# A change to a kernel

A Trainium2 kernel in Tile for eight cores. Each change is traced through the code before it is run; then its result is given, and at the end why.

## The inputs

From the reference program:

~~~python
kernel_name = 'mk_adj_preln_d1_adj_r2_b0ef6a'
_drawn_inputs = setup_float32
def setup_float32(seed: int=0):
    np.random.seed(seed)
    _w = jnp.asarray
    def _rec_inputs():
        import jax
        import jax.numpy as jnp
        _gk = jax.random.key(0)
        x = 7.22e-05 + 1 * jax.random.normal(jax.random.fold_in(_gk, 1), (8, 1024, 512), jnp.float32)
        _a = jax.random.bernoulli(jax.random.fold_in(_gk, 2), 0.0078125, (8, 1024, 1024))
        _a = jnp.logical_or(_a, jnp.swapaxes(_a, -1, -2))
        _a = jnp.logical_or(_a, jnp.eye(1024, dtype=bool))
        _af = _a.astype(jnp.float32)
        _af = _af * jax.random.uniform(jax.random.fold_in(_gk, 3), (8, 1024, 1024), jnp.float32, 0.05, 4.42607)
        adj = _af
        return (x, adj)
    x, adj = _rec_inputs()
    def _L0_gnn_setup():
        import jax, jax.numpy as jnp
        import numpy as np
        NUM_HEADS = 16
        key = jax.random.key(0)
        ks = jax.random.split(key, 7)
        B, N, D = (16, 256, 512)
        return {'x': jax.random.normal(ks[0], (B, N, D), dtype=jnp.float32), 'spatial_encoding': jax.random.normal(ks[1], (B, N, N), dtype=jnp.float32), 'edge_encoding': jax.random.normal(ks[2], (B, N, N), dtype=jnp.float32), 'Wq': jax.random.normal(ks[3], (D, D), dtype=jnp.float32) * D ** (-0.5), 'Wk': jax.random.normal(ks[4], (D, D), dtype=jnp.float32) * D ** (-0.5), 'Wv': jax.random.normal(ks[5], (D, D), dtype=jnp.float32) * D ** (-0.5), 'Wo': jax.random.normal(ks[6], (D, D), dtype=jnp.float32) * D ** (-0.5)}
    _L0_gnn_all = _L0_gnn_setup()
    _L0_gnn_in = {k: v for k, v in _L0_gnn_all.items() if k in ('Wq', 'Wk', 'Wv', 'Wo')}
    del _L0_gnn_all
    return {'x': x, 'adj': adj, 'L0_gnn_Wq': _L0_gnn_in['Wq'], 'L0_gnn_Wk': _L0_gnn_in['Wk'], 'L0_gnn_Wv': _L0_gnn_in['Wv'], 'L0_gnn_Wo': _L0_gnn_in['Wo']}
def setup_float32(seed=0):
    import zlib
    import numpy as np
    out = dict(_drawn_inputs(seed))
    spreads = {}
    factors = {'L0_gnn_Wq': 3.005, 'L0_gnn_Wk': 2.957}
    for name, (base, spread) in spreads.items():
        noise = np.random.default_rng([zlib.crc32(name.encode()), seed]).standard_normal(out[name].shape)
        drawn = base * np.exp(spread * noise) if base else spread * noise
        out[name] = jnp.asarray(drawn.astype(out[name].dtype))
    for name, factor in factors.items():
        out[name] = (out[name] * factor).astype(out[name].dtype)
    return out
def setup_inputs():
    return {k: jnp.asarray(v).astype(jnp.bfloat16) for k, v in setup_float32(0).items()}
~~~

## The kernel

This version passes the check below.

~~~python
import concourse.bass as bass
import concourse.tile as tile
from concourse import mybir
from concourse.masks import make_identity
BF = mybir.dt.bfloat16
F32 = mybir.dt.float32
ALU = mybir.AluOpType
ACTF = mybir.ActivationFunctionType
AX = mybir.AxisListType
def input_shard_spec():
    core = ("core_a", "core_b", "hbm")
    return {"x": (core, None, None), "adj": (core, None, None)}
def kernel(tc, ins, outs):
    nc = tc.nc
    out = outs[0]
    x = ins["x"][0]
    adj = ins["adj"][0]
    Wq, Wk, Wv, Wo = (ins["L0_gnn_W" + c] for c in "qkvo")
    SCALE = 512.0 ** -0.5
    NCH, CW = 4, 256
    groups = [list(range(8))]
    with (
        tc.sbuf_pool(name="const", bufs=1) as cp,
        tc.sbuf_pool(name="work", bufs=2) as wp,
        tc.sbuf_pool(name="pbuf", bufs=10) as pp,
        tc.psum_pool(name="ring", bufs=3) as ring,
        tc.psum_pool(name="misc", bufs=2) as misc,
    ):
        ident = cp.tile([128, 128], BF, name="ident")
        make_identity(nc, ident[:])
        x_sb = cp.tile([128, 8, 512], BF, name="x_sb")
        w_sb = {n: cp.tile([128, 4, 512], BF, name="w_" + n) for n in "qkvo"}
        adj_sb = cp.tile([128, 8, 1024], BF, name="adj_sb")
        xr = x.rearrange("(b p) d -> p b d", p=128)
        adjr = adj.rearrange("(b p) m -> p b m", p=128)
        wr = {n: w[:, :].rearrange("(b p) k -> p b k", p=128) for n, w in zip("qkvo", (Wq, Wk, Wv, Wo))}
        for b in range(0, 8, 2):
            nc.sync.dma_start(out=x_sb[:, b:b + 2, :], in_=xr[:, b:b + 2, :])
        for n in "qk":
            nc.scalar.dma_start(out=w_sb[n][:, 0, :], in_=wr[n][:, 0, :])
        nc.scalar.dma_start(out=adj_sb[:, 0:2, :], in_=adjr[:, 0:2, :])
        nc.sync.dma_start(out=w_sb["v"][:], in_=wr["v"])
        for n in "qk":
            nc.sync.dma_start(out=w_sb[n][:, 1:4, :], in_=wr[n][:, 1:4, :])
        for c in range(1, 4):
            nc.sync.dma_start(out=adj_sb[:, 2 * c:2 * c + 2, :], in_=adjr[:, 2 * c:2 * c + 2, :])
        nc.sync.dma_start(out=w_sb["o"][:], in_=wr["o"])
        hT = cp.tile([128, 4, 1024], BF, name="hT")
        wT = {n: cp.tile([128, 4, 4, 128], BF, name="wT_" + n) for n in "qk"}
        wvT = cp.tile([128, 4, 512], BF, name="wvT")
        woT = cp.tile([128, 4, 512], BF, name="woT")
        qT = cp.tile([128, 4, 1024], BF, name="qT")
        kT = cp.tile([128, 4, 1024], BF, name="kT")
        v_sb = cp.tile([128, 8, 16, 33], BF, name="v_sb")
        nc.gpsimd.memset(v_sb[:], 1.0)
        def w_transpose(n, dblk, eng):
            ps = misc.tile([128, 4, 128], BF, name="ps", tag="misc")
            for kb in range(4):
                nc.tensor.transpose(ps[:, kb, :], w_sb[n][:, dblk, kb * 128:(kb + 1) * 128], ident[:])
            eng(wT[n][:, dblk], ps[:])
        def wv_transpose(eng):
            for db in range(4):
                ps = misc.tile([128, 4, 128], BF, name="ps", tag="misc")
                for kb in range(4):
                    nc.tensor.transpose(ps[:, kb, :], w_sb["v"][:, db, kb * 128:(kb + 1) * 128], ident[:])
                eng(wvT[:, :, db * 128:(db + 1) * 128], ps[:])
        def wo_transpose(eng):
            for jb in range(4):
                ps = misc.tile([128, 4, 128], BF, name="ps", tag="misc")
                for db in range(4):
                    nc.tensor.transpose(ps[:, db, :], w_sb["o"][:, jb, db * 128:(db + 1) * 128], ident[:])
                eng(woT[:, :, jb * 128:(jb + 1) * 128], ps[:])
        E = [None] * NCH
        def make_E(c):
            e = wp.tile([128, 8, CW], BF, name="E", tag="E")
            for half in range(2):
                ps = misc.tile([128, 4, CW], BF, name="ps", tag="misc")
                for mb in range(4):
                    m = half * 4 + mb
                    for nb in range(2):
                        nc.tensor.transpose(
                            ps[:, mb, nb * 128:(nb + 1) * 128],
                            adj_sb[:, 2 * c + nb, m * 128:(m + 1) * 128], ident[:])
                nc.scalar.activation(e[:, half * 4:half * 4 + 4, :], ps[:], ACTF.Exp, scale=2.0)
            E[c] = e
        def qk_proj(g, pool, tag):
            for dst, n, sc in ((qT, "q", SCALE), (kT, "k", None)):
                for half in range(2):
                    ps = pool.tile([128, 512], F32, name="ps", tag=tag)
                    for kb in range(4):
                        nc.tensor.matmul(ps[:], lhsT=wT[n][:, g, kb, :],
                                         rhs=hT[:, kb, half * 512:(half + 1) * 512],
                                         start=kb == 0, stop=kb == 3)
                    d = dst[:, g, half * 512:(half + 1) * 512]
                    if sc is None:
                        nc.vector.tensor_copy(d, ps[:])
                    else:
                        nc.vector.tensor_scalar_mul(d, ps[:], sc)
        def v_proj(m):
            ps = misc.tile([128, 512], F32, name="ps", tag="misc")
            for kb in range(4):
                nc.tensor.matmul(ps[:], lhsT=hT[:, kb, m * 128:(m + 1) * 128], rhs=wvT[:, kb, :],
                                 start=kb == 0, stop=kb == 3)
            nc.vector.tensor_copy(v_sb[:, m, :, 0:32], ps[:].rearrange("p (h d) -> p h d", d=32))
        make_w = nc.scalar.copy
        w_transpose("q", 0, make_w)
        w_transpose("k", 0, make_w)
        for hb in range(2):
            st = wp.tile([128, 4, 6], F32, name="st")
            mv = wp.tile([128, 4, 2], F32, name="mv")
            for b in range(4):
                nc.vector.bn_stats(st[:, b, :], x_sb[:, hb * 4 + b, :])
                nc.vector.bn_aggr(mv[:, b, :], st[:, b, :])
            ve = wp.tile([128, 4], F32, name="ve")
            nc.vector.tensor_scalar_add(ve[:], mv[:, :, 1], 1e-5)
            lnv = wp.tile([128, 4], F32, name="lnv")
            nc.scalar.activation(lnv[:], ve[:], ACTF.Ln)
            rstd = wp.tile([128, 4], F32, name="rstd")
            nc.scalar.activation(rstd[:], lnv[:], ACTF.Exp, scale=-0.5)
            for b in range(4):
                blk = hb * 4 + b
                hn = wp.tile([128, 512], BF, name="hn")
                nc.vector.tensor_scalar(hn[:], x_sb[:, blk, :], mv[:, b, 0:1], rstd[:, b:b + 1],
                                        op0=ALU.subtract, op1=ALU.mult)
                ps = misc.tile([128, 4, 128], BF, name="ps", tag="misc")
                for kb in range(4):
                    nc.tensor.transpose(ps[:, kb, :], hn[:, kb * 128:(kb + 1) * 128], ident[:])
                nc.vector.tensor_scalar_max(hT[:, :, blk * 128:(blk + 1) * 128], ps[:], 0.0)
        make_E(0)
        qk_proj(0, misc, "misc")
        every = [None] * NCH
        o_n = [None] * NCH
        oT = [None] * NCH
        def pv_unit(c, g, P):
            acc = misc.tile([128, 4, 2, 33], F32, name="acc", tag="misc")
            first = True
            for h in range(4):
                for nb in range(2):
                    for m in range(8):
                        nc.tensor.matmul(acc[:, h, nb, :],
                                         lhsT=P[m // 2][:, h, m % 2, nb * 128:(nb + 1) * 128],
                                         rhs=v_sb[:, m, 4 * g + h, :],
                                         start=first, stop=m == 7, skip_group_check=True)
                        first = False
            rc = wp.tile([128, 4, 2, 1], F32, name="rc")
            nc.vector.reciprocal(rc[:], acc[:, :, :, 32:33])
            on = wp.tile([128, 2, 4, 32], BF, name="on")
            nc.vector.tensor_tensor(on[:].rearrange("p nb h d -> p h nb d"), acc[:, :, :, 0:32],
                                    rc[:].broadcast_to([128, 4, 2, 32]), op=ALU.mult)
            ps = misc.tile([128, 2, 128], BF, name="ps", tag="misc")
            for nb in range(2):
                nc.tensor.transpose(ps[:, nb, :], on[:, nb].rearrange("p h d -> p (h d)"), ident[:])
            if g == 0:
                oT[c] = wp.tile([128, 4, 2, 128], BF, name="oT", tag="oT")
            nc.vector.tensor_copy(oT[c][:, g], ps[:])
        def out_unit(c):
            mine = wp.tile([128, 2, 512], BF, name="mine", tag="mine")
            for nb in range(2):
                ps = misc.tile([128, 512], F32, name="ps", tag="misc")
                for g in range(4):
                    nc.tensor.matmul(ps[:], lhsT=oT[c][:, g, nb, :], rhs=woT[:, g, :],
                                     start=g == 0, stop=g == 3)
                nc.vector.tensor_tensor(mine[:, nb, :], ps[:], x_sb[:, 2 * c + nb, :], op=ALU.add)
            ev = wp.tile([128, 8, 1024], BF, name="every", tag="every")
            with tc.collective(replica_groups=groups, shared_outs=[ev[:]], sems=1) as cc:
                inc = cc.remote_dma_broadcast_einops(ev[:], mine[:].rearrange("p a b -> p (a b)"),
                                                     remote_sem=cc.sems[0],
                                                     repeat="R p f -> S p R f")
                cc.wait_inc(cc.sems[0], inc, acquire=[ev[:]])
            for nb in range(2):
                n0 = c * CW + nb * 128
                nc.sync.dma_start(out=out[:, n0:n0 + 128, :].rearrange("r p d -> p r d"),
                                  in_=ev[:].rearrange("p r (a d) -> p r a d", a=2)[:, :, nb, :])
        prev = None
        for c in range(NCH):
            for g in range(4):
                P = []
                for mp in range(4):
                    ex = pp.tile([128, 4, 2, CW], BF, name="ex", tag="ex")
                    for hp in range(2):
                        sc = ring.tile([128, 2, 2, CW], F32, name="sc", tag="sc")
                        for mi in range(2):
                            m = 2 * mp + mi
                            for hh in range(2):
                                h = 2 * hp + hh
                                nc.tensor.matmul(sc[:, hh, mi, :],
                                                 lhsT=kT[32 * h:32 * h + 32, g, m * 128:(m + 1) * 128],
                                                 rhs=qT[32 * h:32 * h + 32, g, c * CW:(c + 1) * CW],
                                                 start=True, stop=True, skip_group_check=True)
                        nc.scalar.activation(ex[:, 2 * hp:2 * hp + 2], sc[:], ACTF.Exp)
                    nc.vector.tensor_tensor(
                        ex[:], ex[:],
                        E[c][:, 2 * mp:2 * mp + 2, :].unsqueeze(1).broadcast_to([128, 4, 2, CW]),
                        op=ALU.mult)
                    P.append(ex)
                if c == 0 and g == 0:
                    wv_transpose(nc.vector.tensor_copy)
                    for m in range(8):
                        v_proj(m)
                if c == 0 and g < 3:
                    w_transpose("q", g + 1, nc.vector.tensor_copy)
                    w_transpose("k", g + 1, nc.vector.tensor_copy)
                    qk_proj(g + 1, misc, "misc")
                if c == 0 and g == 3:
                    wo_transpose(nc.vector.tensor_copy)
                if g == 2 and c < NCH - 1:
                    make_E(c + 1)
                if prev is not None:
                    pv_unit(*prev)
                    if prev[1] == 3:
                        out_unit(prev[0])
                prev = (c, g, P)
        pv_unit(*prev)
        out_unit(NCH - 1)
~~~

## The check

Each version is built for the chip and then run in the instruction-level simulator with its race detector on. The run must end, and the outputs must be finite and agree with the reference within bounds. A version can fail by a data race, a semaphore race, a deadlock, NaN or inf, wrong values, a read of memory that it has not written, or a refusal by the build. The simulator fills memory that was never written with NaN and refuses most reads of bytes that still belong to an earlier tile. Tile gives a tile its slot at its first write; tiles of one tag take their slots in the order in which the code first writes them, while other ready work may be reordered; a deadlock over slots is found when the kernel is built.

## Change 1, to the kernel above

~~~diff
--- before.py
+++ after.py
@@ -1,3 +1,4 @@
+from collections import deque
 import concourse.bass as bass
 import concourse.tile as tile
 from concourse import mybir
@@ -6,10 +7,10 @@
 F32 = mybir.dt.float32
 ALU = mybir.AluOpType
 ACTF = mybir.ActivationFunctionType
-AX = mybir.AxisListType
 def input_shard_spec():
     core = ("core_a", "core_b", "hbm")
     return {"x": (core, None, None), "adj": (core, None, None)}
+WIDTHS = [256, 256, 256, 128, 128]
 def kernel(tc, ins, outs):
     nc = tc.nc
     out = outs[0]
@@ -17,34 +18,42 @@
     adj = ins["adj"][0]
     Wq, Wk, Wv, Wo = (ins["L0_gnn_W" + c] for c in "qkvo")
     SCALE = 512.0 ** -0.5
-    NCH, CW = 4, 256
     groups = [list(range(8))]
+    starts = [sum(WIDTHS[:i]) for i in range(len(WIDTHS))]
+    NCH = len(WIDTHS)
     with (
         tc.sbuf_pool(name="const", bufs=1) as cp,
         tc.sbuf_pool(name="work", bufs=2) as wp,
-        tc.sbuf_pool(name="pbuf", bufs=10) as pp,
+        tc.sbuf_pool(name="pbuf", bufs=15) as pp,
         tc.psum_pool(name="ring", bufs=3) as ring,
         tc.psum_pool(name="misc", bufs=2) as misc,
     ):
-        ident = cp.tile([128, 128], BF, name="ident")
-        make_identity(nc, ident[:])
+        nc.scalar.preload_act_table_set("natural_log_exp_and_others")
         x_sb = cp.tile([128, 8, 512], BF, name="x_sb")
         w_sb = {n: cp.tile([128, 4, 512], BF, name="w_" + n) for n in "qkvo"}
         adj_sb = cp.tile([128, 8, 1024], BF, name="adj_sb")
         xr = x.rearrange("(b p) d -> p b d", p=128)
         adjr = adj.rearrange("(b p) m -> p b m", p=128)
         wr = {n: w[:, :].rearrange("(b p) k -> p b k", p=128) for n, w in zip("qkvo", (Wq, Wk, Wv, Wo))}
-        for b in range(0, 8, 2):
-            nc.sync.dma_start(out=x_sb[:, b:b + 2, :], in_=xr[:, b:b + 2, :])
-        for n in "qk":
-            nc.scalar.dma_start(out=w_sb[n][:, 0, :], in_=wr[n][:, 0, :])
-        nc.scalar.dma_start(out=adj_sb[:, 0:2, :], in_=adjr[:, 0:2, :])
+        nc.sync.dma_start(out=x_sb[:, 0:2, :], in_=xr[:, 0:2, :])
+        nc.scalar.dma_start(out=w_sb["k"][:, 0, :], in_=wr["k"][:, 0, :])
+        nc.sync.dma_start(out=x_sb[:, 2:4, :], in_=xr[:, 2:4, :])
+        nc.scalar.dma_start(out=w_sb["q"][:, 0, :], in_=wr["q"][:, 0, :])
+        nc.sync.dma_start(out=adj_sb[:, 0:2, :], in_=adjr[:, 0:2, :])
+        nc.sync.dma_start(out=x_sb[:, 4:6, :], in_=xr[:, 4:6, :])
+        nc.sync.dma_start(out=x_sb[:, 6:8, :], in_=xr[:, 6:8, :])
+        for n in "kq":
+            nc.sync.dma_start(out=w_sb[n][:, 1:4, :], in_=wr[n][:, 1:4, :])
         nc.sync.dma_start(out=w_sb["v"][:], in_=wr["v"])
-        for n in "qk":
-            nc.sync.dma_start(out=w_sb[n][:, 1:4, :], in_=wr[n][:, 1:4, :])
         for c in range(1, 4):
             nc.sync.dma_start(out=adj_sb[:, 2 * c:2 * c + 2, :], in_=adjr[:, 2 * c:2 * c + 2, :])
         nc.sync.dma_start(out=w_sb["o"][:], in_=wr["o"])
+        ident = cp.tile([128, 128], BF, name="ident")
+        make_identity(nc, ident[:])
+        epst = cp.tile([128, 1], F32, name="epst")
+        nc.vector.memset(epst[:], 1e-5)
+        warm = cp.tile([128, 512], BF, name="warm")
+        nc.vector.memset(warm[:], 0.0)
         hT = cp.tile([128, 4, 1024], BF, name="hT")
         wT = {n: cp.tile([128, 4, 4, 128], BF, name="wT_" + n) for n in "qk"}
         wvT = cp.tile([128, 4, 512], BF, name="wvT")
@@ -53,162 +62,228 @@
         kT = cp.tile([128, 4, 1024], BF, name="kT")
         v_sb = cp.tile([128, 8, 16, 33], BF, name="v_sb")
         nc.gpsimd.memset(v_sb[:], 1.0)
+        wps = ring.tile([128, 512], F32, name="wps", tag="sc")
+        for i in range(10):
+            nc.tensor.matmul(wps[:], lhsT=warm[:, 0:128], rhs=warm[:], start=True, stop=True)
         def w_transpose(n, dblk, eng):
             ps = misc.tile([128, 4, 128], BF, name="ps", tag="misc")
             for kb in range(4):
                 nc.tensor.transpose(ps[:, kb, :], w_sb[n][:, dblk, kb * 128:(kb + 1) * 128], ident[:])
             eng(wT[n][:, dblk], ps[:])
-        def wv_transpose(eng):
+        def wv_transpose(db):
+            ps = misc.tile([128, 4, 128], BF, name="ps", tag="misc")
+            for kb in range(4):
+                nc.tensor.transpose(ps[:, kb, :], w_sb["v"][:, db, kb * 128:(kb + 1) * 128], ident[:])
+            nc.vector.tensor_copy(wvT[:, :, db * 128:(db + 1) * 128], ps[:])
+        def wo_transpose(jb):
+            ps = misc.tile([128, 4, 128], BF, name="ps", tag="misc")
             for db in range(4):
-                ps = misc.tile([128, 4, 128], BF, name="ps", tag="misc")
-                for kb in range(4):
-                    nc.tensor.transpose(ps[:, kb, :], w_sb["v"][:, db, kb * 128:(kb + 1) * 128], ident[:])
-                eng(wvT[:, :, db * 128:(db + 1) * 128], ps[:])
-        def wo_transpose(eng):
-            for jb in range(4):
-                ps = misc.tile([128, 4, 128], BF, name="ps", tag="misc")
-                for db in range(4):
-                    nc.tensor.transpose(ps[:, db, :], w_sb["o"][:, jb, db * 128:(db + 1) * 128], ident[:])
-                eng(woT[:, :, jb * 128:(jb + 1) * 128], ps[:])
+                nc.tensor.transpose(ps[:, db, :], w_sb["o"][:, jb, db * 128:(db + 1) * 128], ident[:])
+            nc.vector.tensor_copy(woT[:, :, jb * 128:(jb + 1) * 128], ps[:])
         E = [None] * NCH
         def make_E(c):
-            e = wp.tile([128, 8, CW], BF, name="E", tag="E")
-            for half in range(2):
-                ps = misc.tile([128, 4, CW], BF, name="ps", tag="misc")
-                for mb in range(4):
-                    m = half * 4 + mb
-                    for nb in range(2):
-                        nc.tensor.transpose(
-                            ps[:, mb, nb * 128:(nb + 1) * 128],
-                            adj_sb[:, 2 * c + nb, m * 128:(m + 1) * 128], ident[:])
-                nc.scalar.activation(e[:, half * 4:half * 4 + 4, :], ps[:], ACTF.Exp, scale=2.0)
+            w = WIDTHS[c]
+            e = wp.tile([128, 8, w], BF, name="E", tag="E")
+            ps = ring.tile([128, 8, w], BF, name="eps", tag="sc")
+            for m in range(8):
+                for nb in range(w // 128):
+                    nc.tensor.transpose(ps[:, m, nb * 128:(nb + 1) * 128],
+                                        adj_sb[:, starts[c] // 128 + nb, m * 128:(m + 1) * 128], ident[:])
+            nc.scalar.activation(e[:], ps[:], ACTF.Exp, scale=2.0)
             E[c] = e
-        def qk_proj(g, pool, tag):
-            for dst, n, sc in ((qT, "q", SCALE), (kT, "k", None)):
-                for half in range(2):
-                    ps = pool.tile([128, 512], F32, name="ps", tag=tag)
-                    for kb in range(4):
-                        nc.tensor.matmul(ps[:], lhsT=wT[n][:, g, kb, :],
-                                         rhs=hT[:, kb, half * 512:(half + 1) * 512],
-                                         start=kb == 0, stop=kb == 3)
-                    d = dst[:, g, half * 512:(half + 1) * 512]
-                    if sc is None:
-                        nc.vector.tensor_copy(d, ps[:])
-                    else:
-                        nc.vector.tensor_scalar_mul(d, ps[:], sc)
+        def k_proj(g, c0, w, eng):
+            ps = misc.tile([128, w], F32, name="ps", tag="misc")
+            for kb in range(4):
+                nc.tensor.matmul(ps[:], lhsT=wT["k"][:, g, kb, :], rhs=hT[:, kb, c0:c0 + w],
+                                 start=kb == 0, stop=kb == 3)
+            eng(kT[:, g, c0:c0 + w], ps[:])
+        def q_proj(g, c0, w):
+            ps = misc.tile([128, w], F32, name="ps", tag="misc")
+            for kb in range(4):
+                nc.tensor.matmul(ps[:], lhsT=wT["q"][:, g, kb, :], rhs=hT[:, kb, c0:c0 + w],
+                                 start=kb == 0, stop=kb == 3)
+            nc.vector.tensor_scalar_mul(qT[:, g, c0:c0 + w], ps[:], SCALE)
         def v_proj(m):
             ps = misc.tile([128, 512], F32, name="ps", tag="misc")
             for kb in range(4):
                 nc.tensor.matmul(ps[:], lhsT=hT[:, kb, m * 128:(m + 1) * 128], rhs=wvT[:, kb, :],
                                  start=kb == 0, stop=kb == 3)
             nc.vector.tensor_copy(v_sb[:, m, :, 0:32], ps[:].rearrange("p (h d) -> p h d", d=32))
-        make_w = nc.scalar.copy
-        w_transpose("q", 0, make_w)
-        w_transpose("k", 0, make_w)
-        for hb in range(2):
-            st = wp.tile([128, 4, 6], F32, name="st")
-            mv = wp.tile([128, 4, 2], F32, name="mv")
-            for b in range(4):
-                nc.vector.bn_stats(st[:, b, :], x_sb[:, hb * 4 + b, :])
+        def ln_pair(bp):
+            st = wp.tile([128, 2, 6], F32, name="st")
+            mv = wp.tile([128, 2, 2], F32, name="mv")
+            for b in range(2):
+                nc.vector.bn_stats(st[:, b, :], x_sb[:, 2 * bp + b, :])
+            for b in range(2):
                 nc.vector.bn_aggr(mv[:, b, :], st[:, b, :])
-            ve = wp.tile([128, 4], F32, name="ve")
-            nc.vector.tensor_scalar_add(ve[:], mv[:, :, 1], 1e-5)
-            lnv = wp.tile([128, 4], F32, name="lnv")
-            nc.scalar.activation(lnv[:], ve[:], ACTF.Ln)
-            rstd = wp.tile([128, 4], F32, name="rstd")
+            lnv = wp.tile([128, 2], F32, name="lnv")
+            nc.scalar.activation(lnv[:], mv[:, :, 1], ACTF.Ln, bias=epst[:])
+            rstd = wp.tile([128, 2], F32, name="rstd")
             nc.scalar.activation(rstd[:], lnv[:], ACTF.Exp, scale=-0.5)
-            for b in range(4):
-                blk = hb * 4 + b
+            ps = misc.tile([128, 4, 256], BF, name="ps", tag="misc")
+            for b in range(2):
                 hn = wp.tile([128, 512], BF, name="hn")
-                nc.vector.tensor_scalar(hn[:], x_sb[:, blk, :], mv[:, b, 0:1], rstd[:, b:b + 1],
+                nc.vector.tensor_scalar(hn[:], x_sb[:, 2 * bp + b, :], mv[:, b, 0:1], rstd[:, b:b + 1],
                                         op0=ALU.subtract, op1=ALU.mult)
-                ps = misc.tile([128, 4, 128], BF, name="ps", tag="misc")
                 for kb in range(4):
-                    nc.tensor.transpose(ps[:, kb, :], hn[:, kb * 128:(kb + 1) * 128], ident[:])
-                nc.vector.tensor_scalar_max(hT[:, :, blk * 128:(blk + 1) * 128], ps[:], 0.0)
-        make_E(0)
-        qk_proj(0, misc, "misc")
-        every = [None] * NCH
-        o_n = [None] * NCH
+                    nc.tensor.transpose(ps[:, kb, b * 128:(b + 1) * 128], hn[:, kb * 128:(kb + 1) * 128], ident[:])
+            nc.scalar.activation(hT[:, :, bp * 256:(bp + 1) * 256], ps[:], ACTF.Relu)
         oT = [None] * NCH
-        def pv_unit(c, g, P):
-            acc = misc.tile([128, 4, 2, 33], F32, name="acc", tag="misc")
-            first = True
+        class PV:
+            def __init__(self, c, g, P):
+                self.c, self.g, self.P, self.first = c, g, P, True
+                self.nbk = WIDTHS[c] // 128
+                self.mpb = 512 // WIDTHS[c]
+            def mm(self, hs, ms):
+                if self.first:
+                    self.acc = misc.tile([128, 4, self.nbk, 33], F32, name="acc", tag="misc")
+                for h in hs:
+                    for nb in range(self.nbk):
+                        for m in ms:
+                            nc.tensor.matmul(self.acc[:, h, nb, :],
+                                             lhsT=self.P[m // self.mpb][:, h, m % self.mpb, nb * 128:(nb + 1) * 128],
+                                             rhs=v_sb[:, m, 4 * self.g + h, :],
+                                             start=self.first, stop=m == 7, skip_group_check=True)
+                            self.first = False
+            def fin(self):
+                c, g, acc, nbk = self.c, self.g, self.acc, self.nbk
+                rc = wp.tile([128, 4, nbk, 1], F32, name="rc")
+                nc.vector.reciprocal(rc[:], acc[:, :, :, 32:33])
+                on = wp.tile([128, nbk, 4, 32], BF, name="on")
+                nc.vector.tensor_tensor(on[:].rearrange("p nb h d -> p h nb d"), acc[:, :, :, 0:32],
+                                        rc[:].broadcast_to([128, 4, nbk, 32]), op=ALU.mult)
+                ps = misc.tile([128, nbk, 128], BF, name="ps", tag="misc")
+                for nb in range(nbk):
+                    nc.tensor.transpose(ps[:, nb, :], on[:, nb].rearrange("p h d -> p (h d)"), ident[:])
+                if g == 0:
+                    oT[c] = wp.tile([128, 4, nbk, 128], BF, name="oT", tag="oT")
+                nc.vector.tensor_copy(oT[c][:, g], ps[:])
+        outps = {}
+        def out_mm(c, nb, gs):
+            if 0 in gs:
+                outps[c, nb] = misc.tile([128, 512], F32, name="ops", tag="misc")
+            for g in gs:
+                nc.tensor.matmul(outps[c, nb][:], lhsT=oT[c][:, g, nb, :], rhs=woT[:, g, :],
+                                 start=g == 0, stop=g == 3)
+        mine = {}
+        def out_fin(c, nb):
+            if nb == 0:
+                mine[c] = wp.tile([128, WIDTHS[c] // 128, 512], BF, name="mine", tag="mine")
+            nc.vector.tensor_tensor(mine[c][:, nb, :], outps[c, nb][:], x_sb[:, starts[c] // 128 + nb, :], op=ALU.add)
+        def send(c):
+            nbk = WIDTHS[c] // 128
+            ev = wp.tile([128, 8, nbk * 512], BF, name="every", tag="every")
+            with tc.collective(replica_groups=groups, shared_outs=[ev[:]], sems=1) as cc:
+                inc = cc.remote_dma_broadcast_einops(ev[:], mine[c][:].rearrange("p a b -> p (a b)"),
+                                                     remote_sem=cc.sems[0], repeat="R p f -> S p R f")
+                cc.wait_inc(cc.sems[0], inc, acquire=[ev[:]])
+            for nb in range(nbk):
+                n0 = starts[c] + nb * 128
+                nc.sync.dma_start(out=out[:, n0:n0 + 128, :].rearrange("r p d -> p r d"),
+                                  in_=ev[:].rearrange("p r (a d) -> p r a d", a=nbk)[:, :, nb, :])
+        bg = deque()
+        done = set()
+        def add(cost, fn, tag=None):
+            bg.append((cost, fn, tag))
+        def run_bg(budget):
+            while bg and budget > 0:
+                cost, fn, tag = bg.popleft()
+                fn()
+                done.add(tag)
+                budget -= cost
+            return budget
+        def force(tag):
+            while tag not in done:
+                cost, fn, t = bg.popleft()
+                fn()
+                done.add(t)
+        def add_out(c):
+            for nb in range(WIDTHS[c] // 128):
+                add(1.0, lambda nb=nb: (out_mm(c, nb, range(4)), out_fin(c, nb)))
+            add(0.0, lambda: send(c))
+        def add_pv(pv):
             for h in range(4):
-                for nb in range(2):
-                    for m in range(8):
-                        nc.tensor.matmul(acc[:, h, nb, :],
-                                         lhsT=P[m // 2][:, h, m % 2, nb * 128:(nb + 1) * 128],
-                                         rhs=v_sb[:, m, 4 * g + h, :],
-                                         start=first, stop=m == 7, skip_group_check=True)
-                        first = False
-            rc = wp.tile([128, 4, 2, 1], F32, name="rc")
-            nc.vector.reciprocal(rc[:], acc[:, :, :, 32:33])
-            on = wp.tile([128, 2, 4, 32], BF, name="on")
-            nc.vector.tensor_tensor(on[:].rearrange("p nb h d -> p h nb d"), acc[:, :, :, 0:32],
-                                    rc[:].broadcast_to([128, 4, 2, 32]), op=ALU.mult)
-            ps = misc.tile([128, 2, 128], BF, name="ps", tag="misc")
-            for nb in range(2):
-                nc.tensor.transpose(ps[:, nb, :], on[:, nb].rearrange("p h d -> p (h d)"), ident[:])
-            if g == 0:
-                oT[c] = wp.tile([128, 4, 2, 128], BF, name="oT", tag="oT")
-            nc.vector.tensor_copy(oT[c][:, g], ps[:])
-        def out_unit(c):
-            mine = wp.tile([128, 2, 512], BF, name="mine", tag="mine")
-            for nb in range(2):
-                ps = misc.tile([128, 512], F32, name="ps", tag="misc")
-                for g in range(4):
-                    nc.tensor.matmul(ps[:], lhsT=oT[c][:, g, nb, :], rhs=woT[:, g, :],
-                                     start=g == 0, stop=g == 3)
-                nc.vector.tensor_tensor(mine[:, nb, :], ps[:], x_sb[:, 2 * c + nb, :], op=ALU.add)
-            ev = wp.tile([128, 8, 1024], BF, name="every", tag="every")
-            with tc.collective(replica_groups=groups, shared_outs=[ev[:]], sems=1) as cc:
-                inc = cc.remote_dma_broadcast_einops(ev[:], mine[:].rearrange("p a b -> p (a b)"),
-                                                     remote_sem=cc.sems[0],
-                                                     repeat="R p f -> S p R f")
-                cc.wait_inc(cc.sems[0], inc, acquire=[ev[:]])
-            for nb in range(2):
-                n0 = c * CW + nb * 128
-                nc.sync.dma_start(out=out[:, n0:n0 + 128, :].rearrange("r p d -> p r d"),
-                                  in_=ev[:].rearrange("p r (a d) -> p r a d", a=2)[:, :, nb, :])
-        prev = None
+                add(0.22 * pv.nbk, lambda h=h: pv.mm([h], range(8)))
+            add(0.3, pv.fin)
+            if pv.g == 3:
+                add_out(pv.c)
+        carry = 0.0
+        cpy = nc.vector.tensor_copy
+        w_transpose("k", 0, nc.scalar.copy)
+        w_transpose("q", 0, nc.scalar.copy)
+        for g in range(1, 4):
+            add(0.3, lambda g=g: w_transpose("k", g, cpy))
+            add(0.3, lambda g=g: w_transpose("q", g, cpy))
+            add(1.05, lambda g=g: k_proj(g, 0, 512, cpy))
+            add(1.05, lambda g=g: k_proj(g, 512, 512, cpy))
+            add(0.5, lambda g=g: q_proj(g, 0, WIDTHS[0]), ("q", 0, g))
+            if g == 1:
+                for db in range(4):
+                    add(0.3, lambda db=db: wv_transpose(db))
+            for m in range(3 * (g - 1), min(8, 3 * g)):
+                add(1.05, lambda m=m: v_proj(m))
+        for jb in range(4):
+            add(0.3, lambda jb=jb: wo_transpose(jb))
         for c in range(NCH):
+            w = WIDTHS[c]
+            mpb = 512 // w
+            last_c = c == NCH - 1
             for g in range(4):
+                last = last_c and g == 3
+                if c + g > 0:
+                    force(("q", c, g))
+                if g == 1 and not last_c:
+                    add(1.0, lambda c=c: make_E(c + 1), ("E", c + 1))
+                if g == 2 and not last_c:
+                    for gg in range(4):
+                        add(0.25 * WIDTHS[c + 1] / 128,
+                            lambda c=c, gg=gg: q_proj(gg, starts[c + 1], WIDTHS[c + 1]), ("q", c + 1, gg))
+                if g == 0 and c > 0:
+                    force(("E", c))
                 P = []
-                for mp in range(4):
-                    ex = pp.tile([128, 4, 2, CW], BF, name="ex", tag="ex")
+                pv = PV(c, g, P)
+                if last:
+                    while bg:
+                        run_bg(100)
+                    out_mm(c, 0, [0, 1, 2])
+                for mp in range(8 // mpb):
+                    if c == 0 and g == 0:
+                        ln_pair(mp)
+                        k_proj(0, mp * 256, 256, nc.vector.tensor_copy)
+                        if mp == 0:
+                            q_proj(0, 0, WIDTHS[0])
+                            make_E(0)
+                    ex = pp.tile([128, 4, mpb, w], BF, name="ex", tag="ex")
                     for hp in range(2):
-                        sc = ring.tile([128, 2, 2, CW], F32, name="sc", tag="sc")
-                        for mi in range(2):
-                            m = 2 * mp + mi
+                        sc = ring.tile([128, 2, mpb, w], F32, name="sc", tag="sc")
+                        for mi in range(mpb):
+                            m = mpb * mp + mi
                             for hh in range(2):
                                 h = 2 * hp + hh
                                 nc.tensor.matmul(sc[:, hh, mi, :],
                                                  lhsT=kT[32 * h:32 * h + 32, g, m * 128:(m + 1) * 128],
-                                                 rhs=qT[32 * h:32 * h + 32, g, c * CW:(c + 1) * CW],
+                                                 rhs=qT[32 * h:32 * h + 32, g, starts[c]:starts[c] + w],
                                                  start=True, stop=True, skip_group_check=True)
                         nc.scalar.activation(ex[:, 2 * hp:2 * hp + 2], sc[:], ACTF.Exp)
-                    nc.vector.tensor_tensor(
-                        ex[:], ex[:],
-                        E[c][:, 2 * mp:2 * mp + 2, :].unsqueeze(1).broadcast_to([128, 4, 2, CW]),
-                        op=ALU.mult)
+                        if last:
+                            nc.vector.tensor_tensor(
+                                ex[:, 2 * hp:2 * hp + 2], ex[:, 2 * hp:2 * hp + 2],
+                                E[c][:, mpb * mp:mpb * (mp + 1), :].unsqueeze(1).broadcast_to([128, 2, mpb, w]),
+                                op=ALU.mult)
+                    if not last:
+                        nc.vector.tensor_tensor(
+                            ex[:], ex[:],
+                            E[c][:, mpb * mp:mpb * (mp + 1), :].unsqueeze(1).broadcast_to([128, 4, mpb, w]),
+                            op=ALU.mult)
                     P.append(ex)
-                if c == 0 and g == 0:
-                    wv_transpose(nc.vector.tensor_copy)
-                    for m in range(8):
-                        v_proj(m)
-                if c == 0 and g < 3:
-                    w_transpose("q", g + 1, nc.vector.tensor_copy)
-                    w_transpose("k", g + 1, nc.vector.tensor_copy)
-                    qk_proj(g + 1, misc, "misc")
-                if c == 0 and g == 3:
-                    wo_transpose(nc.vector.tensor_copy)
-                if g == 2 and c < NCH - 1:
-                    make_E(c + 1)
-                if prev is not None:
-                    pv_unit(*prev)
-                    if prev[1] == 3:
-                        out_unit(prev[0])
-                prev = (c, g, P)
-        pv_unit(*prev)
-        out_unit(NCH - 1)
+                    if last:
+                        pv.mm(range(4), range(mp * mpb, (mp + 1) * mpb))
+                    elif c + g > 0 or mp == 3:
+                        carry = run_bg(carry + 1.3)
+                        carry = min(carry, 0.0)
+                if not last:
+                    add_pv(pv)
+        pv.fin()
+        out_mm(NCH - 1, 0, [3])
+        out_fin(NCH - 1, 0)
+        send(NCH - 1)
~~~

### Trace

1. Diff in order.
 - Hunks 1 and 2 add `deque`, drop `AX`, set `WIDTHS = [256, 256, 256, 128, 128]`.
 - `starts` becomes 0, 256, 512, 768, 896 and `NCH` becomes 5.
 - Pool `pbuf` goes from 10 to 15 slots.
 - A table preload is added, DMAs are reordered, and `epst`, `warm` and ten matmuls into `wps` (tag `sc`) are added.
 - `make_E` uses one ring tile. Projections are split by columns. `ln_pair` works on two blocks and applies Relu on ScalarE.
 - `PV`, `out_mm`, `out_fin` and `send` replace the units. A queue `bg` with `run_bg` and `force` decides emission order. The last group has its own path.

2. Input coverage. `x_sb` gets 0:2, 2:4, 4:6, 6:8. `adj_sb` gets 0:2, then c=1..3 gives 2:8. `w_sb` k and q get block 0, then 1:4; v and o are whole. Each byte is loaded once.

3. SBUF. Const in bytes: ident 256, x 8192, weights 16384, adj 16384, epst 32, warm 1024, hT 8192, wT 8192, wvT and woT 8192, qT and kT 16384, v_sb 8448; total 91680. Work, per slot: E 4096, small statistics about 192, hn 1024, on 512, oT 2048, mine 2048, every 16384; about 26304, doubled 52608. `pbuf` is 15 x 4096 = 61440. The sum is about 205728 against about 208 KiB, so about 7 KiB stays free.

4. PSUM. `sc` is 2 x mpb x w x 4 with mpb*w = 512, so 4096 bytes, two banks, three slots: six banks. `eps` at w=256 is 8 x 256 x 2 = 4096. The misc tiles: `[128,4,256]` BF is 2048, `[128,512]` F32 is 2048, acc is at most 1056. Two more banks give eight.

5. Do different row tiles share a bank? The Trainium skill's PSUM page warns of a collision there. `sc[:, hh, mi, :]` has an hh stride of 2048 bytes at both widths (2x256x4, 4x128x4). Head 2hp stays in the first bank and head 2hp+1 in the second; the next hp takes another tile. No bank sees two row tiles.

6. New operands. `activation(lnv, mv[:, :, 1], Ln, bias=epst[:])` takes a [128,1] F32 SBUF bias, written by `nc.vector.memset(epst[:], 1e-5)` before any `ln_pair`. Relu reads bf16 PSUM and writes bf16 SBUF, which ScalarE may do; it is a filler function of every table set. `warm` is written before the matmuls; `wps` is never read and only frees its slot.

7. First group, c=0 g=0. Trip mp=0: `ln_pair(0)` writes hT 0:256, `k_proj(0, 0, 256)` and `q_proj(0, 0, 256)` follow, then `make_E(0)` from adj blocks 0 and 1. Scores m=0,1 read kT 0:256. Middle trip mp=2: hT and kT 512:768 before m=4,5. Last mp=3: 768:1024 before m=6,7. `run_bg` runs only after mp=3, so `k_proj(1, 512, 512, cpy)` sees a complete hT.

8. Are queued producers traced before their readers? For g=1, `force(("q", 0, 1))` pops both weight transposes, both k projections, then q. For c=1, the q items are queued at c=0 g=2 and E1 at c=0 g=1; `force(("q", c, g))` and `force(("E", c))` drain FIFO until both exist. wv and v items precede every PV, and wo transposes precede every `out_mm`. Every tag forced has been added, so no empty pop. The lambdas bind g, m, c and gg by default arguments; `pv` and the c of `add_out` are parameters.

9. Does lag in `bg` outrun 15 ex slots? Costs ahead of pv(0,0) are 3 x 3.2 + 1.2 + 8.4 + 1.2 = 20.4. Following carry: g0 executes 1.65; g1 reaches 8.15; g2 reaches 16.6; g3 reaches 20.4 at mp=2. At g3 mp=3 the sixteenth ex is traced, and only after it come heads 0 to 2 of pv(0,0); head 3 comes in `force(("q", 1, 0))`. So the sixteenth ex needs ex 0's slot, whose reader stands later in the code.

10. Is that a cycle? The blocked instruction is an Exp on ScalarE, with its DVE multiply. pv(0,0) needs P 0..3 (complete), v_sb (complete) and a misc slot, freed by DVE copies that do not involve the blocked ex. Its matmuls need no ring slot. Scores of ex 15 take two ring slots and `eps` of E1 may take the third. Since ready work may be placed ahead of a blocked first write, pv(0,0) runs, ex 0..3 are released, and ex 15..18 proceed. pv(0,1), which frees the next four, is traced in the same force. The wait is a stall without a cycle, though it depends on that reordering.

11. Later backlog. At c=1 the new work per group is 4 x 0.44 + 0.3 = 2.06 plus projections and output, against 5.2 of budget, so the lag shrinks. With w=128 a group has two trips, 2.6 budget and 2 ex tiles; the costs are 4 x 0.22 + 0.3 = 1.18. The demand stays bounded.

12. Accumulation in acc. Only h=0, nb=0, m=0 has `start`; it clears the bank's bits. Other heads find bits clear and overwrite, then add. Ordinary items split by head only, and the acc tile has its own bank. In the last group, trip 0 covers m 0..3 for all heads and trip 1 m 4..7, with `self.first` False by then, so sums continue.

13. Misc slots at the end. The drained `bg` leaves both free. `out_mm(c, 0, [0, 1, 2])` holds one and acc takes the other. `pv.fin()` needs a third tile `ps`, while `outps` waits for g=3, which needs `ps`. Slots come from the free pool: acc's last reader is the `on` multiply, before the transpose that first writes `ps`, so acc's slot frees. `oT[4]` g 0..2 were written by the drained items. No cycle.

14. Rotating work tiles. E(c+1) reuses E(c-1), whose multiplies were traced earlier. oT, mine and every reuse two chunks back, after their readers. For w=128 E slices are 0:4 and 4:8, `P[m // 4]` has entries 0 and 1, and `m % 4` fits.

15. Output. Rows 0..255, 256..511, 512..767, 768..895, 896..1023 are covered; the residual uses x blocks 6 and 7 for the last two. At nbk=1 `a=1` matches `[128,8,512]`. Each send waits with `acquire=[ev[:]]` before the stores.

16. Weighing. No certain fault appears. The riskiest new accesses are the sixteenth ex write, closed by `force(("q", c, g))` tracing the remaining PV head plus reordering, and the third misc tile in `fin`, closed by the `on` multiply being acc's last reader. The forecast is a pass; what remains is chiefly a slot deadlock at build.

Verdict before the run: it passes the check (chance of passing: 83 in 100).

### Result

The version passed the check.

## Why change 1 passed

A near version read memory that it had not written, or went out of bounds:

~~~text
concourse.bass_interp.WorkerFailure: Worker process crashed during simulation: 1 (exit code 1), 2 (exit code 1), 3 (exit code 1), 4 (exit code 1), 5 (exit code 1), 6 (exit code 1), 7 (exit code 1), 8 (exit code 1)
Worker 1 raised RuntimeError: Attempt to read data for sbuf tensor hT_139 (id: 15) accessed memory that's partially uninitialized
(The other workers' errors are in this exception's `raised`, and on stderr.)
~~~

From that version to this one:

~~~diff
--- before.py
+++ after.py
@@ -279,5 +279,5 @@
                     if last:
                         pv.mm(range(4), range(mp * mpb, (mp + 1) * mpb))
-                    else:
+                    elif c + g > 0 or mp == 3:
                         carry = run_bg(carry + 1.3)
                         carry = min(carry, 0.0)
~~~

The easiest place to break is the first group, where `hT` and the queued projections are written into the code side by side. `ln_pair(mp)` fills only 256 columns of `hT` per trip, while the queue holds `k_proj(g, 0, 512, cpy)` and `k_proj(g, 512, 512, cpy)`. Dependencies follow the order in which the code traces accesses, so a read traced before its writer gets no edge to it.

The line `elif c + g > 0 or mp == 3:` holds the queue back until `ln_pair(3)` has been traced. The first drain then finds all 1024 columns written.

The near version had a plain `else:`. At mp=0 its budget is 1.3. The two weight transposes take 0.6, and 0.7 remains, so `k_proj(1, 0, 512, cpy)` is popped. It reads `hT[:, kb, 0:512]` when only columns 0 to 255 have a writer. The message says that a read of `hT_139` met memory "that's partially uninitialized". It names the tensor but not the instruction, so this first read is the likely one. At mp=1 the budget 0.95 would also pop `k_proj(1, 512, 512, cpy)`, whose columns have no writer yet.

The deciding rule comes from the checker: a matmul's read of never-written memory is refused.

On a chip. No chip run of this version is shown, and a pass in the simulator leaves that open.

The trace in hindsight. The forecast was right. Step 7 decided it: it notes that `run_bg` "runs only after mp=3" and that `k_proj(1, 512, 512, cpy)` then sees a complete `hT`. It did not follow `k_proj(1, 0, 512, cpy)`, the first read to break without the guard, and step 16 ranks other accesses as riskiest.

Step 5 is false in "No bank sees two row tiles": with three slots and alternating hp, a slot used for heads 0 and 1 can next serve heads 2 and 3. Only within one live tile does each bank keep to one row tile; the Exp reading that tile separates the uses.

Step 8 is false in what `force(("q", 0, 1))` pops. The drain after mp=3 has already run both weight transposes and `k_proj(1, 0, 512, cpy)`, the 1.65 of step 9, so the force pops only `k_proj(1, 512, 512, cpy)` and the q projection. The order of producers and readers is unaffected.

The costs in step 9 (20.4; 1.65, 8.15, 16.6) and the SBUF sum 205728 recount correctly. The pass settles that the sixteenth `ex` and the third misc tile cause no build deadlock.

To carry over. When work moves into a queue drained inside a loop that also produces its inputs piece by piece, work out which items the first budget pops and compare their full read ranges with what has been written by that trip.
